# A change to a kernel

A Trainium2 kernel in raw Bass for eight cores. Each change is traced through the code before it is run; then its result is given, and at the end why.

## The inputs

From the reference program:

~~~python
kernel_name = 'mk_seq_preln_d1_jaxref_4096_e9c594'
~~~

The reference program's inputs, by name, type and shape, before any split over the cores:

~~~text
L0_attn_hidden_states: float32 [1, 8192, 4096]
L0_attn_Wq: float32 [4096, 4096]
L0_attn_Wk: float32 [4096, 1024]
L0_attn_Wv: float32 [4096, 1024]
L0_attn_Wo: float32 [4096, 4096]
L0_ffn_qw_gate: int32 [11008, 4096]
L0_ffn_qw_up: int32 [11008, 4096]
L0_ffn_qw_down: int32 [4096, 11008]
L0_ffn_s_gate: float32 [11008, 32]
L0_ffn_z_gate: float32 [11008, 32]
L0_ffn_s_up: float32 [11008, 32]
L0_ffn_z_up: float32 [11008, 32]
L0_ffn_s_down: float32 [4096, 86]
L0_ffn_z_down: float32 [4096, 86]
~~~

## The kernel

This version passes the check below. Parts that the changes do not touch are left out, as marked.

~~~python
import math
import numpy as np
import ml_dtypes
import concourse.bass as bass
import concourse.mybir as mybir
from concourse.bass_utils import run_bass_kernel_spmd
F32 = mybir.dt.float32
BF16 = mybir.dt.bfloat16
I32 = mybir.dt.int32
AF = mybir.ActivationFunctionType
ALU = mybir.AluOpType
AX = mybir.AxisListType
NCORES = 8
S = 8192
H = 4096
TOK = 1024
HALO = 512
LTOK = TOK + HALO
NHT = H // 128
NH = 32
NKV = 8
HD = 128
GQ = NH // NKV
II = 11008
NIT = II // 128
SCALE = 1.0 / math.sqrt(HD)
EPS = 1e-5
THETA = 10000.0
KB = 1024
SBUF_BASE = 16512
NEG = -1e30
NKVS = 2 * NKV
NSL = NKVS + NH + 32
NRING = NSL - 4
STEPS = [(s, c) for c in range(3) for s in range(3)]
STEPS += [(s, c) for s in range(3, NKVS) for c in range(3)]
NST = len(STEPS)
EV = [("t", t) for t in range(4)]
EV += [("s", 0), ("t", 4), ("s", 1), ("t", 5), ("s", 2), ("t", 6), ("t", 7)]
EV += [("s", 3), ("t", 8), ("s", 4), ("t", 9), ("s", 5), ("t", 10), ("t", 11)]
EV += [("s", i) for i in range(6, NST)]
NAS = NKV * 8 * GQ
FILL = [(tt, dt) for lo, hi in ((0, 16), (16, 28)) for tt in range(2) for dt in range(lo, hi)]
FILL += [(tt, dt) for tt in range(2, 6) for dt in range(28)]
FILL += [(tt, dt) for lo, hi in ((0, 8), (8, 28)) for tt in (6, 7) for dt in range(lo, hi)]
NPRE = 32
PT = [32, 32, 22]
P0 = [0, 32, 64]
DCH = [[(0, 16), (16, 32)], [(0, 16), (16, 32)], [(0, 16), (16, 22)]]
DSUB = [[(0, 32)], [(0, 32)], [(0, 16), (16, 20), (20, 22)]]
CW = 16 * 128
NQ = 4
NB = 5
WHERE = []
# ... lines 55 to 57 left out
NCH = len(WHERE)
def gu_chunk(j, c):
    r = min(j // 32, 2)
    return r * NHT * 2 + j * 4 + c
def dn_chunk(m, c):
    return sum(PT[:m // NHT + 1]) * 4 + m * 2 + c
def cv(buf, a, b):
    return buf.ap().rearrange("p (k i) -> p k i", i=128)[:, a:b, :]
def pt_bank(n):
    return n % 5 % 2
ROW_BUF = [(0, 1), (1, 1), (4, 1), (5, 1), (2, 1), (3, 1), (0, 2), (1, 2), (2, 2), (3, 2), (0, 3), (1, 3)]
def row_of(t):
    return HALO + t * 128 if t < 8 else (t - 8) * 128
def first_token(c):
    return (c + 1) % 3 * 512
def fill_at(u):
    return 13 * u // 2
def k_steps(n):
    return len([1 for s, _ in STEPS[:n] if s % 2 == 0])
def v_steps(n):
    return len([1 for s, _ in STEPS[:n] if s % 2 == 1])
def build_program():
    nc = bass.Bass("TRN2", target_bir_lowering=False)
    def dram_in(name, shape, dt):
        return nc.dram_tensor(name, list(shape), dt, kind="ExternalInput").ap()
    def sb(name, shape, dtype, off):
        return nc.alloc_sbuf_tensor_at(name, shape, dtype, offset=SBUF_BASE + int(off))
    def sem(name):
        return nc.alloc_semaphore(name)
    x0s = dram_in("x0s", [LTOK, H], F32)
# ... lines 88 to 96 left out
    y_t = nc.dram_tensor("y_t", [H, TOK], F32, kind="ExternalOutput").ap()
    scr_x1 = nc.dram_tensor("scr_x1", [TOK, H], BF16, kind="Internal").ap()
    scr_xt = nc.dram_tensor("scr_xt", [NHT, 128, 4, 256], BF16, kind="Internal").ap()
    scr_y = [nc.dram_tensor(f"scr_y{r}", [H, TOK], F32, kind="Internal").ap() for r in range(2)]
    OFF_C = 0
    OFF_M = 12 * KB
    OFF_A = 13.5 * KB
    OFF_SL = 77.5 * KB
    OFF_R = 149.5 * KB
    OFF_W = 181.5 * KB
    tabk = sb("tabk", [128, 2 * LTOK], F32, OFF_C)
    tabq = sb("tabq", [128, 2 * TOK], F32, OFF_C)
    masks = sb("masks", [128, 768], BF16, OFF_C + 8 * KB)
    diag = [sb(f"diag{i}", [128, 128], BF16, OFF_C + 10 * KB + i * 256) for i in range(4)]
    bst2 = sb("bst2", [128, 8 * 48], F32, OFF_C + 10.5 * KB)
    ident = sb("ident", [128, 128], BF16, OFF_M)
    c_zero = sb("c_zero", [128, 1], F32, OFF_M + 256)
    root0 = sb("root0", [128, 1], F32, OFF_M + 1120)
    c_mh = sb("c_mh", [128, 1], F32, OFF_M + 1152)
    c_eps = sb("c_eps", [128, 1], F32, OFF_M + 1088)
# ... lines 117 to 119 left out
    nmx = sb("nmx", [128, 4], F32, OFF_M + 992)
    ssum = sb("ssum", [128, 4], F32, OFF_M + 1024)
    rsum = sb("rsum", [128, 4], F32, OFF_M + 1056)
    xo = sb("xo", [128, NHT * TOK], BF16, OFF_A)
    x1 = sb("x1", [128, 8 * H], BF16, OFF_A)
    x0e = [sb(f"x0e{i}", [128, 512], F32, OFF_A + i * 8 * KB + 6 * KB) for i in range(8)]
    hT = sb("hT", [128, 32 * TOK], BF16, OFF_A)
    kT = [sb(f"kT{g}", [128, LTOK], BF16, OFF_SL + (g + 1) * 8 * KB) for g in range(NKV)]
    vB = [sb(f"vB{g}", [128, 12 * 128], BF16, OFF_SL + (g + 1) * 8 * KB + 3 * KB) for g in range(NKV)]
# ... lines 129 to 135 left out
    x0st += [sb(f"x0st{i + 2}", [128, H], F32, OFF_R + i * 16 * KB) for i in range(2)]
    x0st += [sb(f"x0st{i + 4}", [128, H], F32, OFF_A + 32 * KB + i * 16 * KB) for i in range(2)]
    rt2q = sb("rt2q", [128, 512], F32, OFF_SL + 70 * KB)
    x0c = [sb(f"x0c{i}", [128, 512], F32, OFF_SL + 64 * KB + i * 2 * KB) for i in range(4)]
    xh = sb("xh", [128, NHT * HALO], BF16, OFF_R)
    qT = [sb(f"qT{i}", [128, GQ * TOK], BF16, OFF_R + i * 8 * KB) for i in range(2)]
    probs = [sb(f"probs{i}", [128, 640], BF16, OFF_R + 16 * KB + i * 1280) for i in range(3)]
    pT = [sb(f"pT{i}", [128, 2560], BF16, OFF_R + 16 * KB + 3840 + i * 5 * KB) for i in range(2)]
    rt1q = sb("rt1q", [128, 512], F32, OFF_R + 16 * KB + 3840 + 10 * KB)
    wl = [sb(f"wl{i}", [128, H], BF16, OFF_R + i * 8 * KB) for i in range(4)]
    w = [sb(f"w{i}", [128, H], BF16, OFF_W + i * 8 * KB) for i in range(3)]
    o_qw = [OFF_W, OFF_W + 8 * KB, OFF_R, OFF_R + 8 * KB]
    o_wb = [OFF_W + 16 * KB] + [OFF_R + 16 * KB + i * 4 * KB for i in range(4)]
    qw = [sb(f"qw{i}", [128, CW], I32, o_qw[i]) for i in range(NQ)]
    qf = [sb(f"qf{i}", [128, CW], F32, o_qw[i]) for i in range(NQ)]
# ... lines 151 to 159 left out
    def psum(name, shape, dtype):
        return nc.psum_tensor(name, shape, dtype)
# ... lines 162 to 171 left out
        ps = [s0, s1]
        pr = [b0, b1]
# ... lines 174 to 202 left out
    v_k = sem("v_k")
    a_vt = sem("a_vt")
    t_vt = sem("t_vt")
    v_v = sem("v_v")
    t_q = sem("t_q")
    v_rq = sem("v_rq")
    v_q = sem("v_q")
    t_s = sem("t_s")
    v_mx = sem("v_mx")
    a_ex = sem("a_ex")
    v_rc = sem("v_rc")
    v_dg = sem("v_dg")
    t_tb = sem("t_tb")
    a_pe = sem("a_pe")
    t_pv = sem("t_pv")
    v_at = sem("v_at")
    x0_ld = [sem(f"x0_ld{i}") for i in range(4)]
    xe_ld = sem("xe_ld")
    t_po = sem("t_po")
    v_po = sem("v_po")
    t_wf = sem("t_wf")
    t_wo = sem("t_wo")
# ... lines 225 to 252 left out
    attnT3 = attnT.ap().rearrange("p (h t) -> p h t", t=TOK)
    def xn_dst(t, q):
        if t >= 8:
            return xh3[:, 8 * q:8 * q + 8, (t - 8) * 128:(t - 7) * 128]
        return xo4[:, t // 4, 8 * q:8 * q + 8, t % 4 * 128:(t % 4 + 1) * 128]
    def eight(buf):
        return buf.ap().rearrange("p (k t) -> p k t", t=128)
    def xn_chunk(ht, c):
        if c == 2:
            return xh[:, ht * HALO:(ht + 1) * HALO]
        return xo[:, (c * NHT + ht) * 512:(c * NHT + ht + 1) * 512]
    def load_gu_chunk(sync, n):
        r, _, tile, c = WHERE[n]
        j = P0[r] + tile
        if c == 0:
            sync.dma_start(szg[j % 2][:], szgu_in[j]).then_inc(sg_ld[j % 2], 16)
        sync.dma_start(qw[n % NQ][:], qgu_in[j, c // 2, :, (c % 2) * CW:(c % 2 + 1) * CW]
                       ).then_inc(qw_ld[n % NQ], 16)
    def sp_prog(sync):
        sync.dma_start(ident[:], id_in[:]).then_inc(i_ld, 16)
        for t in range(12):
            b = ROW_BUF[t][0]
            if t >= 6:
                sync.wait_ge(a_n, t - 5 if t < 8 else t - 3)
            if t == 0:
                sync.dma_start(x0st[b][:, 0:2048], x0s[row_of(t):row_of(t) + 128, 0:2048]
# ... lines 279 to 281 left out
                continue
            sync.dma_start(x0st[b][:], x0s[row_of(t):row_of(t) + 128, :]).then_inc(x_ld[b], 16)
            if t == 4:
                sync.dma_start(tabk[:], csk_in[:]).then_inc(k_ld, 16)
        sync.wait_ge(v_k, 3 * NKV)
        sync.dma_start(tabq[:], csq_in[:]).then_inc(q_ld, 16)
        sync.dma_start(masks[:], mk_in[:]).then_inc(q_ld, 16)
        sync.wait_ge(t_q, 2 * NH)
        for tt in range(8):
            sync.dma_start(x0e[tt][:], x0s[HALO + tt * 128:HALO + (tt + 1) * 128, 0:512]
                           ).then_inc(xe_ld, 16)
        sync.wait_ge(v_at, 64)
        for i in range(4):
            sync.dma_start(x0c[i][:], x0s[HALO + i * 128:HALO + (i + 1) * 128, 512:1024]
                           ).then_inc(x0_ld[i], 16)
        for i in range(64):
            oc, tt = i // 8, i % 8
            sync.wait_ge(v_o, i + 1)
            sync.dma_start(scr_x1[tt * 128:(tt + 1) * 128, oc * 512:(oc + 1) * 512],
                           x1[:, tt * H + oc * 512:tt * H + (oc + 1) * 512]
# ... lines 302 to 307 left out
            if i == 55:
                load_gu_chunk(sync, 0)
                load_gu_chunk(sync, 1)
        sync.wait_ge(t_o, 64)
        for n in range(2, NCH):
            r, down, tile, c = WHERE[n]
            if n >= NQ:
                sync.wait_ge(v_w, n - NQ + 1)
            if not down:
                j = P0[r] + tile
                if c == 0 and j >= 2:
                    sync.wait_ge(v_w, gu_chunk(j - 2, 3) + 1)
                load_gu_chunk(sync, n)
            else:
# ... lines 322 to 330 left out
    def row_transposes(tensor, t):
        tensor.wait_ge(a_n, t + 1)
        for q in range(4):
            if t >= 1 and q == 0:
                tensor.wait_ge(v_t, t)
            elif t >= 1:
                tensor.wait_ge(a_t, 3 * (t - 1) + q)
            for i in range(8):
                ht = 8 * q + i
                mm = tensor.transpose(ptr[q][:, i * 128:(i + 1) * 128],
                                      xnst[t % 2][:, ht * 128:(ht + 1) * 128], ident[:])
            mm.then_inc(t_t, 1)
    def kv_step(tensor, i):
# ... lines 344 to 352 left out
        for ht in range(NHT):
            mm = tensor.matmul(pkv[i % 3][:], w[s % 3][:, ht * 128:(ht + 1) * 128], xn_chunk(ht, c),
                               start=(ht == 0), stop=(ht == NHT - 1))
        mm.then_inc(t_kv, 1)
    def v_transposes(tensor, i):
        iv = v_steps(i)
        tensor.wait_ge(a_vt, iv + 1)
        if iv >= 1:
            tensor.wait_ge(v_v, iv)
        for b in range(4):
            mm = tensor.transpose(pvt[:, b * 128:(b + 1) * 128],
                                  vt[iv % 2][:, b * 128:(b + 1) * 128], ident[:])
        mm.then_inc(t_vt, 1)
    def q_part(tensor, e, lo, hi):
        k, h = e // 4, e // 8
        n = NKVS + h
        if e % 4 == 0 and lo == 0:
            if e % 8 == 0:
                tensor.wait_ge(w_ld[n % 3], 16 * (n // 3 + 1))
            if k >= 2:
                tensor.wait_ge(v_rq, 3 * (k - 1))
        for i in range(lo, hi):
            ht = 8 * (e % 4) + i
            mm = tensor.matmul(pq[k % 2][:], w[n % 3][:, ht * 128:(ht + 1) * 128],
                               xn_chunk(ht, k % 2), start=(ht == 0), stop=(ht == NHT - 1))
        if e % 4 == 3 and hi == 8:
            mm.then_inc(t_q, 1)
    def scores(tensor, s):
        g, qt, hh = s // 32, s // 4 % 8, s % 4
        tensor.wait_ge(v_q, 2 * (4 * g + hh) + qt // 4 + 1)
        if s >= 2:
            tensor.wait_ge(a_ex, s - 1)
        p = ps[s % 2]
        qq = qT[g % 2][:, hh * TOK + qt * 128:hh * TOK + (qt + 1) * 128]
        k0 = qt * 128
        wd = 128 if qt >= 4 else 128 * (4 - qt)
        m0 = 128 if qt >= 4 else 256
        tensor.matmul(p[:, 0:512], qq, kT[g][:, k0:k0 + 512], start=True, stop=False)
        tensor.matmul(p[:, 0:wd], ident[:], masks[:, m0:m0 + wd], start=False, stop=True)
        tensor.matmul(p[:, 512:640], qq, kT[g][:, k0 + 512:k0 + 640], start=True, stop=False)
        tensor.matmul(p[:, 512:640], ident[:], masks[:, 0:128],
                      start=False, stop=True).then_inc(t_s, 1)
    def p_transposes(tensor, s):
        tensor.wait_ge(v_dg, s + 1)
        for j in range(5):
            b = 5 * s + j
            idx, i = b // 20, b // 4 % 5
            if b % 4 == 0:
                if i >= 2:
                    tensor.wait_ge(a_pe, 5 * idx + i - 1)
                elif idx >= 1 and i == 0:
                    tensor.wait_ge(a_pe, 5 * idx)
                elif idx >= 1:
                    tensor.wait_ge(v_at, idx)
            tensor.matmul(pr[pt_bank(b // 4)][:, b % 4 * 128:(b % 4 + 1) * 128],
                          probs[s % 3][:, j * 128:(j + 1) * 128], diag[s % 4][:],
                          start=True, stop=True).then_inc(t_tb, 1)
    def attend(tensor, idx):
        g, qt = idx // 8, idx % 8
        tensor.wait_ge(a_pe, 5 * idx + 5)
        p4 = pT[idx % 2].ap().rearrange("p (h j q) -> p h j q", h=GQ, j=5)
        for j in range(5):
            mm = tensor.matmul(pr[1][:], vB[g][:, (qt + j) * 128:(qt + j + 1) * 128], p4[:, :, j, :],
                               start=(j == 0), stop=(j == 4))
        mm.then_inc(t_pv, 1)
    def wo_part(tensor, lo, hi):
        for i in range(lo, hi):
            tt, dt = FILL[i]
            if dt == 0 and tt < 2:
                tensor.wait_ge(v_at, 48)
                tensor.wait_ge(v_rq, 3 * (2 * NH - 1 + tt))
            elif dt == 0:
                tensor.wait_ge(v_po, tt - 1)
            n = NKVS + NH + dt // 8
            if tt == 0 and dt == 24:
                tensor.wait_ge(v_at, 56)
                tensor.wait_ge(wl_ld[0], 16)
            elif tt == 0 and dt % 8 == 0:
                tensor.wait_ge(w_ld[n % 3], 16 * (n // 3 + 1))
            buf = w[n % 3] if dt < 24 else wl[0]
            mm = tensor.matmul(pq[tt % 2][:], attnT[:, dt * TOK + tt * 128:dt * TOK + (tt + 1) * 128],
                               buf[:, dt % 8 * 512:(dt % 8 + 1) * 512],
                               start=(dt == 0), stop=(dt == 27))
            if dt == 27:
                mm.then_inc(t_po, 1)
            elif tt == 7 and dt == 7:
                mm.then_inc(t_wf, 1)
    def x1_transposes(tensor, tt):
        for q in range(4):
            tensor.wait_ge(a_n2 if q < 2 else v_n2, tt + 1)
            if tt == 7 and q >= 2:
                tensor.wait_ge(v_o, 64)
            elif tt >= 1:
                tensor.wait_ge(v_t2 if q % 2 == 0 else a_t2, 2 * (tt - 1) + q // 2 + 1)
            for i in range(8):
                ht = 8 * q + i
                mm = tensor.transpose(ptn[tt][q][:, i * 128:(i + 1) * 128],
                                      x1[:, tt * H + ht * 128:tt * H + (ht + 1) * 128], ident[:])
            mm.then_inc(t_t2, 1)
    def last_tile(tensor, pst):
        for hf in range(2):
            for k in range(PT[2]):
                n = NCH - 2 + k // 16
                mm = tensor.matmul(pst[:, hf * 512:(hf + 1) * 512],
                                   wb[n % NB][:, k % 16 * 128:(k % 16 + 1) * 128],
                                   hT[:, k * TOK + hf * 512:k * TOK + (hf + 1) * 512],
                                   start=(k == 0), stop=(k == PT[2] - 1))
            mm.then_inc(t_w, 1)
    def pe_prog(tensor):
        tensor.wait_ge(i_ld, 16)
# ... lines 463 to 478 left out
        for s in range(NAS):
            e = NPRE + s
            u = e - 8 * NH
            scores(tensor, s)
            if e < 8 * NH:
                q_part(tensor, e, 0, 4)
            else:
                wo_part(tensor, fill_at(u), fill_at(u) + 3)
            if s >= 5 and s % 4 == 1:
                attend(tensor, s // 4 - 1)
            elif s >= 1:
                p_transposes(tensor, s - 1)
            if e < 8 * NH:
                q_part(tensor, e, 4, 8)
            else:
                wo_part(tensor, fill_at(u) + 3, fill_at(u + 1))
            if s >= 5 and s % 4 == 1:
                p_transposes(tensor, s - 1)
        wo_part(tensor, fill_at(32), fill_at(32) + 6)
        p_transposes(tensor, NAS - 1)
        wo_part(tensor, fill_at(32) + 6, len(FILL))
        attend(tensor, NAS // 4 - 1)
        tensor.wait_ge(v_at, 64)
        for tt in range(8):
            if tt < 2:
                tensor.wait_ge(v_po, 7 + tt)
            for dt in range(28, NHT):
                mm = tensor.matmul(po[tt][:], attnT[:, dt * TOK + tt * 128:dt * TOK + (tt + 1) * 128],
                                   wl[0][:, dt % 8 * 512:(dt % 8 + 1) * 512],
                                   start=(dt == 28), stop=(dt == NHT - 1))
            mm.then_inc(t_o, 1)
        for oc in range(1, 7):
            for kq in range(4):
                n = NKVS + NH + 4 * oc + kq
                tensor.wait_ge(w_ld[(n - 1) % 3], 16 * ((n - 1) // 3 + 1))
                for tt in range(8):
# ... lines 515 to 522 left out
                    if kq == 3:
                        mm.then_inc(t_o, 1)
                    elif tt == 7:
                        mm.then_inc(t_wo, 1)
        for i in range(4):
            tensor.wait_ge(wl_ld[i], 32 if i == 0 else 16)
        for tt in range(8):
# ... lines 530 to 610 left out
    def row_evict(vector, t):
        vector.wait_ge(t_t, 4 * t + 1)
        if t == 8:
            vector.wait_ge(a_n, 10)
        vector.tensor_copy(xn_dst(t, 0), eight(ptr[0])).then_inc(v_t, 1)
    def k_evict(vector, i):
# ... lines 617 to 621 left out
        c0 = first_token(c)
        vector.tensor_tensor(rt1k[0:64, :], p[64:128, :], tabk[0:64, LTOK + c0:LTOK + c0 + 512],
                             ALU.mult).then_inc(v_rk, 1)
        vector.tensor_tensor(rt1k[64:128, :], p[0:64, :], tabk[64:128, LTOK + c0:LTOK + c0 + 512],
                             ALU.mult).then_inc(v_rk, 1)
        vector.tensor_tensor(rt2k[:, :], p[:, :], tabk[:, c0:c0 + 512], ALU.mult).then_inc(v_rk, 1)
        vector.wait_ge(v_rk, 3 * (n + 1))
        vector.tensor_tensor(kT[s // 2][:, c0:c0 + 512], rt2k[:, :], rt1k[:, :],
                             ALU.add).then_inc(v_k, 1)
    def v_evict(vector, i):
        s, c = STEPS[i]
        iv = v_steps(i)
        vector.wait_ge(t_vt, iv + 1)
        c0 = first_token(c)
        vector.tensor_copy(vB[s // 2][:, c0:c0 + 512], pvt[:, 0:512]).then_inc(v_v, 1)
    def q_rope(vector, k, part):
        h, ch = k // 2, k % 2
        c0 = ch * 512
        p = pq[k % 2]
        if part == 0:
            vector.wait_ge(t_q, k + 1)
            vector.wait_ge(v_q, k)
            vector.tensor_tensor(rt1q[0:64, :], p[64:128, :], tabq[0:64, TOK + c0:TOK + c0 + 512],
                                 ALU.mult).then_inc(v_rq, 1)
        elif part == 1:
            vector.tensor_tensor(rt1q[64:128, :], p[0:64, :], tabq[64:128, TOK + c0:TOK + c0 + 512],
                                 ALU.mult).then_inc(v_rq, 1)
        elif part == 2:
            vector.tensor_tensor(rt2q[:, :], p[:, :], tabq[:, c0:c0 + 512], ALU.mult).then_inc(v_rq, 1)
        else:
            vector.wait_ge(v_rq, 3 * (k + 1))
            if h >= 8:
                vector.wait_ge(t_s, 32 * (h // 4 - 1))
            col = h % 4 * TOK + c0
            vector.tensor_tensor(qT[h // 4 % 2][:, col:col + 512], rt2q[:, :], rt1q[:, :],
                                 ALU.add).then_inc(v_q, 1)
    def diagonal(vector, s):
        vector.wait_ge(a_ex, s + 1)
        if s >= 4:
            vector.wait_ge(t_tb, 5 * (s - 3))
        vector.reciprocal(rsum[:, s % 4:s % 4 + 1], ssum[:, s % 4:s % 4 + 1]).then_inc(v_rc, 1)
        vector.wait_ge(v_rc, s + 1)
        vector.tensor_scalar(diag[s % 4][:], ident[:], rsum[:, s % 4:s % 4 + 1], None,
                             ALU.mult).then_inc(v_dg, 1)
    def attn_evict(vector, idx):
        g, qt = idx // 8, idx % 8
        vector.wait_ge(t_pv, idx + 1)
        vector.tensor_copy(attnT3[:, g * GQ:(g + 1) * GQ, qt * 128:(qt + 1) * 128],
                           pr[1].ap().rearrange("p (h q) -> p h q", h=GQ)).then_inc(v_at, 1)
    def wo_evict(vector, tt):
        vector.wait_ge(t_po, tt + 1)
        if tt == 0:
            vector.wait_ge(xe_ld, 128)
        vector.tensor_tensor(x0e[tt][:], pq[tt % 2][:], x0e[tt][:], ALU.add).then_inc(v_po, 1)
    def x1_evict(vector, i):
        oc, tt = i // 8, i % 8
        blk = x1[:, tt * H + oc * 512:tt * H + (oc + 1) * 512]
        vector.wait_ge(t_o, i + 1)
        if oc >= 1:
            vector.wait_ge(x0_ld[i % 4], 16 * (i // 4 - 1))
        else:
            vector.wait_ge(v_po, tt + 1)
        vector.tensor_tensor(blk, po[tt if oc < 7 else tt % 2][:],
                             x0c[i % 4][:] if oc >= 1 else x0e[tt][:], ALU.add).then_inc(v_o, 1)
        vector.wait_ge(v_o, i + 1)
        vector.bn_stats(bst2[:, tt * 48 + oc * 6:tt * 48 + oc * 6 + 6], blk).then_inc(v_os, 1)
    def x1_stats(vector, tt):
        st = mv2[tt]
        vector.wait_ge(v_os, 56 + tt + 1)
        vector.bn_aggr(st[:, 0:2], bst2[:, tt * 48:(tt + 1) * 48]).then_inc(v_s2, 1)
    def x1_norm(vector, tt):
        st = mv2[tt]
        vector.wait_ge(a_sq, 1 + tt + 1)
        vector.reciprocal(st[:, 2:3], st[:, 2:3]).then_inc(v_s2, 1)
        vector.wait_ge(v_s2, 3 * tt + 2)
        vector.tensor_scalar(st[:, 3:4], st[:, 0:1], st[:, 2:3], -1.0,
                             ALU.mult, ALU.mult).then_inc(v_s2, 1)
        vector.wait_ge(v_s2, 3 * tt + 3)
        vector.wait_ge(x_st, 56 * 16)
        vector.wait_ge(xl_st[tt], 16)
        half = x1[:, tt * H + 2048:(tt + 1) * H]
        vector.tensor_scalar(half, half, st[:, 2:3], st[:, 3:4], ALU.mult, ALU.add).then_inc(v_n2, 1)
    def x2_evict(vector, tt):
        for q in (0, 2):
            vector.wait_ge(t_t2, 4 * tt + q + 1)
            vector.tensor_copy(x2nT3[:, 8 * q:8 * q + 8, tt * 128:(tt + 1) * 128],
                               eight(ptn[tt][q])).then_inc(v_t2, 1)
# ... lines 709 to 738 left out
    def dve_prog(vector):
# ... lines 740 to 756 left out
            if kind == "s" and i >= 2 and STEPS[i - 2][0] % 2 == 1:
                v_evict(vector, i - 2)
            late = [i] if kind == "s" else []
        v_evict(vector, NST - 2)
        vector.wait_ge(q_ld, 32)
        for k in range(NPRE // 4 - 1):
            for part in range(4):
                q_rope(vector, k, part)
            if k == 0:
                v_evict(vector, NST - 1)
        vector.wait_ge(i_ld, 16)
        for s in range(NAS):
            if s >= 1:
                diagonal(vector, s - 1)
            vector.wait_ge(t_s, s + 1)
            vector.tensor_reduce(nmx[:, s % 4:s % 4 + 1], ps[s % 2][:, 0:640],
                                 axis=AX.X, op=ALU.max, negate=True).then_inc(v_mx, 1)
            k = NPRE // 4 - 1 + s // 4
            if k < 2 * NH:
                q_rope(vector, k, s % 4)
            if s >= 5 and s % 4 == 1:
                attn_evict(vector, s // 4 - 1)
            u = NPRE + s - 8 * NH
            if u >= 1:
                for i in range(fill_at(u - 1), fill_at(u)):
                    if FILL[i][1] == 27:
                        wo_evict(vector, FILL[i][0])
        diagonal(vector, NAS - 1)
        wo_evict(vector, 6)
        wo_evict(vector, 7)
        attn_evict(vector, NAS // 4 - 1)
        for i in range(56):
            x1_evict(vector, i)
        for tt in range(8):
            if tt == 4:
                dequantize(vector, 0)
            x1_evict(vector, 56 + tt)
# ... lines 794 to 799 left out
        for n in range(1, NCH + NB):
            if n >= NCH + NB - 2:
# ... lines 802 to 808 left out
                vector.tensor_tensor(yo[m % 2][:, cols], pp[(NHT - 1) % 4][:, cols],
                                     yi[m % 2][:, cols], ALU.add).then_inc(v_y, 1)
            elif n >= NB:
                r, down, tile, c = WHERE[n - NB]
                if not down and c == 3:
# ... lines 814 to 816 left out
                    vector.tensor_tensor(hT[:, tile * TOK:(tile + 1) * TOK], sil[j % 2][:],
                                         pp[2 * (tile % 2) + 1][:], ALU.mult).then_inc(v_h, 1)
                    if r == 0:
                        vector.wait_ge(xr_ld[j % 2], (j // 2 + 1) * 16)
# ... lines 821 to 825 left out
                if down and c == 1:
# ... lines 827 to 833 left out
                    if r == 0:
                        vector.tensor_tensor(
                            yo[m % 2].ap().rearrange("p (t a i) -> p t a i", a=4, i=32),
                            pp[tile % 4].ap().rearrange("p (t a i) -> p t a i", a=4, i=32),
                            yib[m % 2].ap().rearrange("p (a t i) -> p t a i", a=4, i=32),
                            ALU.add).then_inc(v_y, 1)
                    else:
                        vector.tensor_tensor(yo[m % 2][:], pp[tile % 4][:], yi[m % 2][:],
                                             ALU.add).then_inc(v_y, 1)
            if n < NCH:
                dequantize(vector, n)
    def row_normalize(scalar, t):
        st = mv[t % 2]
        scalar.wait_ge(g_b, 3 * t + 3)
        if t >= 2:
            scalar.wait_ge(t_t, 4 * (t - 1))
        scalar.activation(xnst[t % 2][:], x0st[ROW_BUF[t][0]][:], AF.Identity, bias=st[:, 3:4],
                          scale=st[:, 2:3]).then_inc(a_n, 1)
    def xt_load(scalar, m):
        scalar.dma_start(xr[m % 2].ap().rearrange("p (t h) -> p t h", h=128),
                         scr_x1.rearrange("(t p) h -> p t h", p=128)[:, :, m * 128:(m + 1) * 128]
                         ).then_inc(xr_ld[m % 2], 16)
    def xt_store(scalar, m):
        scalar.wait_ge(v_xt, m + 1)
        for a in range(4):
            scalar.dma_start(scr_xt[m, :, a, :].rearrange("(b h) x -> h b x", b=4),
                             xq[m % 2][a * 32:(a + 1) * 32, :].rearrange("h (b x) -> h b x", b=4)
                             ).then_inc(xt_st[m % 2], 16)
    def act_prog(scalar):
        scalar.wait_ge(v_pre, 1)
        row_normalize(scalar, 0)
        late = None
        for kind, i in EV:
            if kind == "t":
                if i + 1 < 12 and i % 4 != 3:
# ... lines 869 to 871 left out
                for q in (1, 2, 3):
                    scalar.wait_ge(t_t, 4 * i + q + 1)
                    scalar.activation(xn_dst(i, q), eight(ptr[q]), AF.Copy).then_inc(a_t, 1)
                if i + 1 < 12 and i % 4 == 3:
                    row_normalize(scalar, i + 1)
            if late is not None:
                iv = v_steps(late)
                scalar.wait_ge(t_kv, late + 1)
                if iv >= 2:
                    scalar.wait_ge(t_vt, iv - 1)
                scalar.activation(vt[iv % 2][:], pkv[late % 3][:], AF.Copy).then_inc(a_vt, 1)
            late = i if kind == "s" and STEPS[i][0] % 2 == 1 else None
        iv = v_steps(late)
        scalar.wait_ge(t_kv, late + 1)
        scalar.wait_ge(t_vt, iv - 1)
        scalar.activation(vt[iv % 2][:], pkv[late % 3][:], AF.Copy).then_inc(a_vt, 1)
        nb = 0
        for s in range(NAS + 1):
            if s < NAS:
                scalar.wait_ge(v_mx, s + 1)
                if s >= 3:
                    scalar.wait_ge(t_tb, 5 * (s - 2))
                if s >= 4:
                    scalar.wait_ge(v_dg, s - 3)
                scalar.activation(probs[s % 3][:], ps[s % 2][:, 0:640], AF.Exp,
                                  bias=nmx[:, s % 4:s % 4 + 1],
                                  accum_out=ssum[:, s % 4:s % 4 + 1]).then_inc(a_ex, 1)
            while 4 * nb + 4 <= 5 * s:
                idx = nb // 5
                scalar.wait_ge(t_tb, 4 * nb + 4)
                if idx >= 2:
                    scalar.wait_ge(t_pv, idx - 1)
                scalar.activation(pT[idx % 2][:, nb % 5 * 512:(nb % 5 + 1) * 512], pr[pt_bank(nb)][:],
                                  AF.Copy).then_inc(a_pe, 1)
                nb += 1
        scalar.wait_ge(v_at, 64)
        scalar.activation(root0[:], c_zero[:], AF.Sqrt, bias=c_eps[:]).then_inc(a_sq, 1)
        scalar.wait_ge(x_st, 56 * 16)
        for tt in range(9):
            if tt < 8:
                scalar.wait_ge(v_s2, 3 * tt + 1)
                scalar.activation(mv2[tt][:, 2:3], mv2[tt][:, 1:2], AF.Sqrt,
                                  bias=c_eps[:]).then_inc(a_sq, 1)
            if tt >= 1:
                for q in (1, 3):
                    scalar.wait_ge(t_t2, 4 * (tt - 1) + q + 1)
                    scalar.activation(x2nT3[:, 8 * q:8 * q + 8, (tt - 1) * 128:tt * 128],
                                      eight(ptn[tt - 1][q]), AF.Copy).then_inc(a_t2, 1)
            if tt < 8:
                half = x1[:, tt * H:tt * H + 2048]
                scalar.wait_ge(v_s2, 3 * tt + 3)
                scalar.wait_ge(xl_st[tt], 16)
                scalar.activation(half, half, AF.Identity, bias=mv2[tt][:, 3:4],
                                  scale=mv2[tt][:, 2:3]).then_inc(a_n2, 1)
        xt_load(scalar, 0)
        xt_load(scalar, 1)
        for r in range(3):
            for tile in range(PT[r]):
# ... lines 930 to 935 left out
                scalar.activation(sil[j % 2][:], pp[2 * (tile % 2)][:], AF.Silu,
                                  bias=c_zero[:]).then_inc(a_si, 1)
                if r == 0 and tile >= 1:
                    xt_store(scalar, tile - 1)
# ... lines 940 to 968 left out
        for i in range(2):
            scalar.wait_ge(y_st[i], (3 * NHT // 2 + i) * 16)
    def row_scale(gpsimd, t):
        st = mv[t % 2]
        gpsimd.wait_ge(v_b, 2 * t + 2)
        gpsimd.tensor_tensor(st[:, 1:2], st[:, 1:2], c_eps[:], ALU.add).then_inc(g_b, 1)
        gpsimd.wait_ge(g_b, 3 * t + 1)
        gpsimd.tensor_tensor(st[:, 2:3], st[:, 1:2], c_mh[:], ALU.pow).then_inc(g_b, 1)
        gpsimd.wait_ge(g_b, 3 * t + 2)
        gpsimd.tensor_scalar(st[:, 3:4], st[:, 0:1], st[:, 2:3], -1.0,
                             ALU.mult, ALU.mult).then_inc(g_b, 1)
    def pool_prog(gpsimd):
        gpsimd.wait_ge(v_pre, 1)
        for t in range(12):
            row_scale(gpsimd, t)
            if t in (1, 2, 4):
                n = t // 2 if t > 1 else 0
                gpsimd.wait_ge(a_n, t)
                gpsimd.dma_start(w[n][:], w_in[n]).then_inc(w_ld[n], 16)
        for n in range(3, NSL):
            m = n - 3
            if n >= NRING:
                if n == NRING:
                    gpsimd.wait_ge(v_at, 64)
                    gpsimd.wait_ge(t_o, 8)
                gpsimd.dma_start(wl[n - NRING][:], w_in[n]).then_inc(wl_ld[n - NRING], 16)
                continue
            if n == NKVS + NH + 3:
                gpsimd.wait_ge(t_s, 32 * (NKV - 1))
                gpsimd.dma_start(wl[0][:], w_in[n]).then_inc(wl_ld[0], 16)
                continue
            slot = n if n < NKVS + NH + 3 else n - 1
            if m >= NKVS + NH + 4:
                oc, kq = (m - NKVS - NH) // 4, (m - NKVS - NH) % 4
                if kq < 3:
                    gpsimd.wait_ge(t_wo, 3 * oc + kq - 2)
                else:
                    gpsimd.wait_ge(t_o, 8 * oc + 8)
            elif n == NKVS + NH + 4:
                gpsimd.wait_ge(t_wf, 1)
            elif m >= NKVS + NH:
                gpsimd.wait_ge(t_po, 8)
            elif m >= NKVS:
                gpsimd.wait_ge(t_q, 2 * (m - NKVS) + 2)
            else:
                gpsimd.wait_ge(t_kv, STEPS.index((m, 2)) + 1)
            gpsimd.dma_start(w[slot % 3][:], w_in[n]).then_inc(w_ld[slot % 3], 16)
    with nc.Block() as block:
        block.sync(sp_prog)
        block.tensor(pe_prog)
        block.vector(dve_prog)
        block.scalar(act_prog)
        block.gpsimd(pool_prog)
    nc.finalize()
    return nc
_CACHE = {}
# ... lines 1025 to 1032 left out
    def cols(w):
        return w.reshape(NHT, 128, -1, 128).transpose(2, 1, 0, 3).reshape(-1, 128, H)
# ... lines 1035 to 1041 left out
    idx = np.concatenate([
        p[None, :] * 64 + np.arange(64)[:, None],
        8192 + p[None, :] * 16 + np.arange(16)[:, None],
        10240 + p[None, :] * 4 + np.arange(4)[:, None],
        10752 + p[None, :] * 2 + np.arange(2)[:, None]])
    runs = [p // 2, 64 + p // 8, 80 + p // 32, 84 + p // 64]
    def gu(q):
        q = np.asarray(q, dtype=np.int32)[idx.reshape(-1)].reshape(NIT, 128, 128, NHT)
        return q.transpose(0, 2, 3, 1).reshape(NIT, 128, NHT * 128)
    def gu_s(s):
        s = np.asarray(s, dtype=np.float32)[idx.reshape(-1)].reshape(NIT, 128, 32)
        return np.repeat(s.transpose(0, 2, 1), 4, axis=1)
# ... lines 1054 to 1067 left out
    ident = np.eye(128, dtype=np.float32).astype(ml_dtypes.bfloat16)
# ... lines 1069 to 1074 left out
        lo = c * TOK - HALO
# ... lines 1076 to 1098 left out
def kernel(**inputs):
    if "nc" not in _CACHE:
        _CACHE["nc"] = build_program()
    nc = _CACHE["nc"]
    in_maps = _host_inputs(inputs)
    res = run_bass_kernel_spmd(nc, in_maps, core_ids=list(range(NCORES)))
    parts = [np.asarray(res.results[c]["y_t"], dtype=np.float32).reshape(32, 128, TOK)
             .transpose(2, 1, 0).reshape(TOK, H) for c in range(NCORES)]
    return np.concatenate(parts, axis=0).reshape(1, S, H)
~~~

## The check

Each version is built for the chip and then run in the instruction-level simulator with its race detector on. The run must end, and the outputs must be finite and agree with the reference within bounds. A version can fail by a data race, a semaphore race, a deadlock, NaN or inf, wrong values, a read of memory that it has not written, or a refusal by the build. The simulator fills memory that was never written with NaN and refuses most reads of bytes that still belong to an earlier tile. The race detector takes semaphore waits and drains, with what follows from them, as order. Queue order serves between TensorE's matmuls and transposes, except in the row-tile case below; on another engine it does not order a compute instruction's write after an earlier compute instruction's read, whatever the distance. It also counts as data races, when nothing orders them, two engines on one PSUM bank and 32-partition quadrant, reads included; two matmuls from different row tiles of one tiling mode into one bank and quadrant; and two Pool instructions in which different Q7 cores both read or both write the same 16 partitions, the cores being counted from each operand's start partition. A wait on an engine's compute instruction covers its earlier compute instructions. Most reads of SBUF or PSUM bytes last written under another tensor's name are refused, padding included.

## Change 1, to the kernel above

~~~diff
--- before.py
+++ after.py
@@ -63,8 +63,6 @@
     return sum(PT[:m // NHT + 1]) * 4 + m * 2 + c
 def cv(buf, a, b):
     return buf.ap().rearrange("p (k i) -> p k i", i=128)[:, a:b, :]
-def pt_bank(n):
-    return n % 5 % 2
 ROW_BUF = [(0, 1), (1, 1), (4, 1), (5, 1), (2, 1), (3, 1), (0, 2), (1, 2), (2, 2), (3, 2), (0, 3), (1, 3)]
 def row_of(t):
     return HALO + t * 128 if t < 8 else (t - 8) * 128
@@ -107,7 +105,6 @@
     tabk = sb("tabk", [128, 2 * LTOK], F32, OFF_C)
     tabq = sb("tabq", [128, 2 * TOK], F32, OFF_C)
     masks = sb("masks", [128, 768], BF16, OFF_C + 8 * KB)
-    diag = [sb(f"diag{i}", [128, 128], BF16, OFF_C + 10 * KB + i * 256) for i in range(4)]
     bst2 = sb("bst2", [128, 8 * 48], F32, OFF_C + 10.5 * KB)
     ident = sb("ident", [128, 128], BF16, OFF_M)
     c_zero = sb("c_zero", [128, 1], F32, OFF_M + 256)
@@ -139,9 +136,10 @@
     x0c = [sb(f"x0c{i}", [128, 512], F32, OFF_SL + 64 * KB + i * 2 * KB) for i in range(4)]
     xh = sb("xh", [128, NHT * HALO], BF16, OFF_R)
     qT = [sb(f"qT{i}", [128, GQ * TOK], BF16, OFF_R + i * 8 * KB) for i in range(2)]
-    probs = [sb(f"probs{i}", [128, 640], BF16, OFF_R + 16 * KB + i * 1280) for i in range(3)]
-    pT = [sb(f"pT{i}", [128, 2560], BF16, OFF_R + 16 * KB + 3840 + i * 5 * KB) for i in range(2)]
-    rt1q = sb("rt1q", [128, 512], F32, OFF_R + 16 * KB + 3840 + 10 * KB)
+    probs = [sb(f"probs{i}", [128, 640], BF16, OFF_C + 9.5 * KB + i * 1280) for i in range(2)]
+    tq = [sb(f"tq{i}", [128, 1280], BF16, OFF_R + 16 * KB + i * 2560) for i in range(2)]
+    pT = [sb(f"pT{i}", [128, 2560], BF16, OFF_R + 21 * KB + i * 5 * KB) for i in range(2)]
+    rt1q = sb("rt1q", [128, 512], F32, OFF_W + 24 * KB)
     wl = [sb(f"wl{i}", [128, H], BF16, OFF_R + i * 8 * KB) for i in range(4)]
     w = [sb(f"w{i}", [128, H], BF16, OFF_W + i * 8 * KB) for i in range(3)]
     o_qw = [OFF_W, OFF_W + 8 * KB, OFF_R, OFF_R + 8 * KB]
@@ -206,16 +204,16 @@
     v_v = sem("v_v")
     t_q = sem("t_q")
     v_rq = sem("v_rq")
-    v_q = sem("v_q")
+    g_q = sem("g_q")
     t_s = sem("t_s")
     v_mx = sem("v_mx")
     a_ex = sem("a_ex")
     v_rc = sem("v_rc")
-    v_dg = sem("v_dg")
-    t_tb = sem("t_tb")
-    a_pe = sem("a_pe")
+    a_nm = sem("a_nm")
+    v_tb = sem("v_tb")
+    p_ld = [sem(f"p_ld{i}") for i in range(4)]
     t_pv = sem("t_pv")
-    v_at = sem("v_at")
+    a_at = sem("a_at")
     x0_ld = [sem(f"x0_ld{i}") for i in range(4)]
     xe_ld = sem("xe_ld")
     t_po = sem("t_po")
@@ -286,11 +284,23 @@
         sync.wait_ge(v_k, 3 * NKV)
         sync.dma_start(tabq[:], csq_in[:]).then_inc(q_ld, 16)
         sync.dma_start(masks[:], mk_in[:]).then_inc(q_ld, 16)
-        sync.wait_ge(t_q, 2 * NH)
-        for tt in range(8):
-            sync.dma_start(x0e[tt][:], x0s[HALO + tt * 128:HALO + (tt + 1) * 128, 0:512]
-                           ).then_inc(xe_ld, 16)
-        sync.wait_ge(v_at, 64)
+        for p in range(NAS // 2):
+            if p == (8 * NH - NPRE) // 2:
+                sync.wait_ge(t_q, 2 * NH)
+                for tt in range(8):
+                    sync.dma_start(x0e[tt][:], x0s[HALO + tt * 128:HALO + (tt + 1) * 128, 0:512]
+                                   ).then_inc(xe_ld, 16)
+            sync.wait_ge(v_tb, 2 * p + 2)
+            if p >= 4:
+                sync.wait_ge(t_pv, p // 2 - 1)
+            src = tq[p % 2].ap().rearrange("p (h b x) -> p h b x", h=2, b=4)
+            dst = pT[p // 2 % 2].ap().rearrange("p (h a x) -> p h a x", h=GQ, a=4)
+            h0 = p % 2 * 2
+            for a in range(4):
+                for b in range(4):
+                    sync.dma_start(dst[b * 32:(b + 1) * 32, h0:h0 + 2, a, :],
+                                   src[a * 32:(a + 1) * 32, :, b, :]).then_inc(p_ld[p % 4], 16)
+        sync.wait_ge(a_at, 64)
         for i in range(4):
             sync.dma_start(x0c[i][:], x0s[HALO + i * 128:HALO + (i + 1) * 128, 512:1024]
                            ).then_inc(x0_ld[i], 16)
@@ -379,7 +389,7 @@
             mm.then_inc(t_q, 1)
     def scores(tensor, s):
         g, qt, hh = s // 32, s // 4 % 8, s % 4
-        tensor.wait_ge(v_q, 2 * (4 * g + hh) + qt // 4 + 1)
+        tensor.wait_ge(g_q, 2 * (4 * g + hh) + qt // 4 + 1)
         if s >= 2:
             tensor.wait_ge(a_ex, s - 1)
         p = ps[s % 2]
@@ -392,40 +402,28 @@
         tensor.matmul(p[:, 512:640], qq, kT[g][:, k0 + 512:k0 + 640], start=True, stop=False)
         tensor.matmul(p[:, 512:640], ident[:], masks[:, 0:128],
                       start=False, stop=True).then_inc(t_s, 1)
-    def p_transposes(tensor, s):
-        tensor.wait_ge(v_dg, s + 1)
-        for j in range(5):
-            b = 5 * s + j
-            idx, i = b // 20, b // 4 % 5
-            if b % 4 == 0:
-                if i >= 2:
-                    tensor.wait_ge(a_pe, 5 * idx + i - 1)
-                elif idx >= 1 and i == 0:
-                    tensor.wait_ge(a_pe, 5 * idx)
-                elif idx >= 1:
-                    tensor.wait_ge(v_at, idx)
-            tensor.matmul(pr[pt_bank(b // 4)][:, b % 4 * 128:(b % 4 + 1) * 128],
-                          probs[s % 3][:, j * 128:(j + 1) * 128], diag[s % 4][:],
-                          start=True, stop=True).then_inc(t_tb, 1)
     def attend(tensor, idx):
         g, qt = idx // 8, idx % 8
-        tensor.wait_ge(a_pe, 5 * idx + 5)
-        p4 = pT[idx % 2].ap().rearrange("p (h j q) -> p h j q", h=GQ, j=5)
+        for p in (2 * idx, 2 * idx + 1):
+            tensor.wait_ge(p_ld[p % 4], 256 * (p // 4 + 1))
+        if idx >= 2:
+            tensor.wait_ge(a_at, idx - 1)
+        p5 = pT[idx % 2].ap().rearrange("p (h a j i) -> p h a j i", h=GQ, a=4, j=5)
         for j in range(5):
-            mm = tensor.matmul(pr[1][:], vB[g][:, (qt + j) * 128:(qt + j + 1) * 128], p4[:, :, j, :],
-                               start=(j == 0), stop=(j == 4))
+            mm = tensor.matmul(pr[idx % 2][:], vB[g][:, (qt + j) * 128:(qt + j + 1) * 128],
+                               p5[:, :, :, j, :], start=(j == 0), stop=(j == 4))
         mm.then_inc(t_pv, 1)
     def wo_part(tensor, lo, hi):
         for i in range(lo, hi):
             tt, dt = FILL[i]
             if dt == 0 and tt < 2:
-                tensor.wait_ge(v_at, 48)
+                tensor.wait_ge(a_at, 48)
                 tensor.wait_ge(v_rq, 3 * (2 * NH - 1 + tt))
             elif dt == 0:
                 tensor.wait_ge(v_po, tt - 1)
             n = NKVS + NH + dt // 8
             if tt == 0 and dt == 24:
-                tensor.wait_ge(v_at, 56)
+                tensor.wait_ge(a_at, 56)
                 tensor.wait_ge(wl_ld[0], 16)
             elif tt == 0 and dt % 8 == 0:
                 tensor.wait_ge(w_ld[n % 3], 16 * (n // 3 + 1))
@@ -484,21 +482,16 @@
                 q_part(tensor, e, 0, 4)
             else:
                 wo_part(tensor, fill_at(u), fill_at(u) + 3)
-            if s >= 5 and s % 4 == 1:
-                attend(tensor, s // 4 - 1)
-            elif s >= 1:
-                p_transposes(tensor, s - 1)
+            if s >= 10 and s % 4 == 2:
+                attend(tensor, s // 4 - 2)
             if e < 8 * NH:
                 q_part(tensor, e, 4, 8)
             else:
                 wo_part(tensor, fill_at(u) + 3, fill_at(u + 1))
-            if s >= 5 and s % 4 == 1:
-                p_transposes(tensor, s - 1)
-        wo_part(tensor, fill_at(32), fill_at(32) + 6)
-        p_transposes(tensor, NAS - 1)
-        wo_part(tensor, fill_at(32) + 6, len(FILL))
+        wo_part(tensor, fill_at(32), len(FILL))
+        attend(tensor, NAS // 4 - 2)
         attend(tensor, NAS // 4 - 1)
-        tensor.wait_ge(v_at, 64)
+        tensor.wait_ge(a_at, 64)
         for tt in range(8):
             if tt < 2:
                 tensor.wait_ge(v_po, 7 + tt)
@@ -640,7 +633,7 @@
         p = pq[k % 2]
         if part == 0:
             vector.wait_ge(t_q, k + 1)
-            vector.wait_ge(v_q, k)
+            vector.wait_ge(g_q, k)
             vector.tensor_tensor(rt1q[0:64, :], p[64:128, :], tabq[0:64, TOK + c0:TOK + c0 + 512],
                                  ALU.mult).then_inc(v_rq, 1)
         elif part == 1:
@@ -648,26 +641,20 @@
                                  ALU.mult).then_inc(v_rq, 1)
         elif part == 2:
             vector.tensor_tensor(rt2q[:, :], p[:, :], tabq[:, c0:c0 + 512], ALU.mult).then_inc(v_rq, 1)
-        else:
-            vector.wait_ge(v_rq, 3 * (k + 1))
-            if h >= 8:
-                vector.wait_ge(t_s, 32 * (h // 4 - 1))
-            col = h % 4 * TOK + c0
-            vector.tensor_tensor(qT[h // 4 % 2][:, col:col + 512], rt2q[:, :], rt1q[:, :],
-                                 ALU.add).then_inc(v_q, 1)
-    def diagonal(vector, s):
+    def reciprocal(vector, s):
         vector.wait_ge(a_ex, s + 1)
         if s >= 4:
-            vector.wait_ge(t_tb, 5 * (s - 3))
+            vector.wait_ge(a_nm, s - 3)
         vector.reciprocal(rsum[:, s % 4:s % 4 + 1], ssum[:, s % 4:s % 4 + 1]).then_inc(v_rc, 1)
-        vector.wait_ge(v_rc, s + 1)
-        vector.tensor_scalar(diag[s % 4][:], ident[:], rsum[:, s % 4:s % 4 + 1], None,
-                             ALU.mult).then_inc(v_dg, 1)
-    def attn_evict(vector, idx):
-        g, qt = idx // 8, idx % 8
-        vector.wait_ge(t_pv, idx + 1)
-        vector.tensor_copy(attnT3[:, g * GQ:(g + 1) * GQ, qt * 128:(qt + 1) * 128],
-                           pr[1].ap().rearrange("p (h q) -> p h q", h=GQ)).then_inc(v_at, 1)
+    def block_transpose(vector, s):
+        p = s // 2
+        vector.wait_ge(a_nm, s + 1)
+        if p >= 2 and s % 2 == 0:
+            vector.wait_ge(p_ld[(p - 2) % 4], 256 * ((p - 2) // 4 + 1))
+        col = s % 2 * 640
+        vector.transpose(tq[p % 2][:, col:col + 640].rearrange("p (b j i) -> p b j i", b=4, i=32),
+                         probs[s % 2].ap().rearrange("p (j b k) -> p b j k", j=5, k=32)
+                         ).then_inc(v_tb, 1)
     def wo_evict(vector, tt):
         vector.wait_ge(t_po, tt + 1)
         if tt == 0:
@@ -760,31 +747,29 @@
         v_evict(vector, NST - 2)
         vector.wait_ge(q_ld, 32)
         for k in range(NPRE // 4 - 1):
-            for part in range(4):
+            for part in range(3):
                 q_rope(vector, k, part)
             if k == 0:
                 v_evict(vector, NST - 1)
         vector.wait_ge(i_ld, 16)
         for s in range(NAS):
-            if s >= 1:
-                diagonal(vector, s - 1)
             vector.wait_ge(t_s, s + 1)
             vector.tensor_reduce(nmx[:, s % 4:s % 4 + 1], ps[s % 2][:, 0:640],
                                  axis=AX.X, op=ALU.max, negate=True).then_inc(v_mx, 1)
             k = NPRE // 4 - 1 + s // 4
-            if k < 2 * NH:
+            if k < 2 * NH and s % 4 < 3:
                 q_rope(vector, k, s % 4)
-            if s >= 5 and s % 4 == 1:
-                attn_evict(vector, s // 4 - 1)
+            if s >= 1:
+                block_transpose(vector, s - 1)
+            reciprocal(vector, s)
             u = NPRE + s - 8 * NH
             if u >= 1:
                 for i in range(fill_at(u - 1), fill_at(u)):
                     if FILL[i][1] == 27:
                         wo_evict(vector, FILL[i][0])
-        diagonal(vector, NAS - 1)
+        block_transpose(vector, NAS - 1)
         wo_evict(vector, 6)
         wo_evict(vector, 7)
-        attn_evict(vector, NAS // 4 - 1)
         for i in range(56):
             x1_evict(vector, i)
         for tt in range(8):
@@ -859,6 +844,12 @@
             scalar.dma_start(scr_xt[m, :, a, :].rearrange("(b h) x -> h b x", b=4),
                              xq[m % 2][a * 32:(a + 1) * 32, :].rearrange("h (b x) -> h b x", b=4)
                              ).then_inc(xt_st[m % 2], 16)
+    def attn_evict(scalar, idx):
+        g, qt = idx // 8, idx % 8
+        scalar.wait_ge(t_pv, idx + 1)
+        scalar.activation(attnT3[:, g * GQ:(g + 1) * GQ, qt * 128:(qt + 1) * 128],
+                          pr[idx % 2].ap().rearrange("p (h q) -> p h q", h=GQ),
+                          AF.Copy).then_inc(a_at, 1)
     def act_prog(scalar):
         scalar.wait_ge(v_pre, 1)
         row_normalize(scalar, 0)
@@ -885,26 +876,24 @@
         scalar.wait_ge(t_kv, late + 1)
         scalar.wait_ge(t_vt, iv - 1)
         scalar.activation(vt[iv % 2][:], pkv[late % 3][:], AF.Copy).then_inc(a_vt, 1)
-        nb = 0
-        for s in range(NAS + 1):
-            if s < NAS:
-                scalar.wait_ge(v_mx, s + 1)
-                if s >= 3:
-                    scalar.wait_ge(t_tb, 5 * (s - 2))
-                if s >= 4:
-                    scalar.wait_ge(v_dg, s - 3)
-                scalar.activation(probs[s % 3][:], ps[s % 2][:, 0:640], AF.Exp,
-                                  bias=nmx[:, s % 4:s % 4 + 1],
-                                  accum_out=ssum[:, s % 4:s % 4 + 1]).then_inc(a_ex, 1)
-            while 4 * nb + 4 <= 5 * s:
-                idx = nb // 5
-                scalar.wait_ge(t_tb, 4 * nb + 4)
-                if idx >= 2:
-                    scalar.wait_ge(t_pv, idx - 1)
-                scalar.activation(pT[idx % 2][:, nb % 5 * 512:(nb % 5 + 1) * 512], pr[pt_bank(nb)][:],
-                                  AF.Copy).then_inc(a_pe, 1)
-                nb += 1
-        scalar.wait_ge(v_at, 64)
+        for s in range(NAS):
+            scalar.wait_ge(v_mx, s + 1)
+            if s >= 2:
+                scalar.wait_ge(v_tb, s - 1)
+            if s >= 4:
+                scalar.wait_ge(v_rc, s - 3)
+            scalar.activation(probs[s % 2][:], ps[s % 2][:, 0:640], AF.Exp,
+                              bias=nmx[:, s % 4:s % 4 + 1],
+                              accum_out=ssum[:, s % 4:s % 4 + 1]).then_inc(a_ex, 1)
+            if s >= 11 and s % 4 == 3:
+                attn_evict(scalar, s // 4 - 2)
+            scalar.wait_ge(a_ex, s + 1)
+            scalar.wait_ge(v_rc, s + 1)
+            scalar.activation(probs[s % 2][:], probs[s % 2][:], AF.Identity, bias=c_zero[:],
+                              scale=rsum[:, s % 4:s % 4 + 1]).then_inc(a_nm, 1)
+        attn_evict(scalar, NAS // 4 - 2)
+        attn_evict(scalar, NAS // 4 - 1)
+        scalar.wait_ge(a_at, 64)
         scalar.activation(root0[:], c_zero[:], AF.Sqrt, bias=c_eps[:]).then_inc(a_sq, 1)
         scalar.wait_ge(x_st, 56 * 16)
         for tt in range(9):
@@ -977,6 +966,14 @@
         gpsimd.wait_ge(g_b, 3 * t + 2)
         gpsimd.tensor_scalar(st[:, 3:4], st[:, 0:1], st[:, 2:3], -1.0,
                              ALU.mult, ALU.mult).then_inc(g_b, 1)
+    def q_add(gpsimd, k):
+        h, ch = k // 2, k % 2
+        gpsimd.wait_ge(v_rq, 3 * (k + 1))
+        if h >= 8:
+            gpsimd.wait_ge(t_s, 32 * (h // 4 - 1))
+        col = h % 4 * TOK + ch * 512
+        gpsimd.tensor_tensor(qT[h // 4 % 2][:, col:col + 512], rt2q[:, :], rt1q[:, :],
+                             ALU.add).then_inc(g_q, 1)
     def pool_prog(gpsimd):
         gpsimd.wait_ge(v_pre, 1)
         for t in range(12):
@@ -989,7 +986,7 @@
             m = n - 3
             if n >= NRING:
                 if n == NRING:
-                    gpsimd.wait_ge(v_at, 64)
+                    gpsimd.wait_ge(a_at, 64)
                     gpsimd.wait_ge(t_o, 8)
                 gpsimd.dma_start(wl[n - NRING][:], w_in[n]).then_inc(wl_ld[n - NRING], 16)
                 continue
@@ -1009,10 +1006,13 @@
             elif m >= NKVS + NH:
                 gpsimd.wait_ge(t_po, 8)
             elif m >= NKVS:
+                q_add(gpsimd, 2 * (m - NKVS))
                 gpsimd.wait_ge(t_q, 2 * (m - NKVS) + 2)
             else:
                 gpsimd.wait_ge(t_kv, STEPS.index((m, 2)) + 1)
             gpsimd.dma_start(w[slot % 3][:], w_in[n]).then_inc(w_ld[slot % 3], 16)
+            if NKVS <= m < NKVS + NH:
+                q_add(gpsimd, 2 * (m - NKVS) + 1)
     with nc.Block() as block:
         block.sync(sp_prog)
         block.tensor(pe_prog)
~~~

### Trace

1. Hunks in order.
- `pt_bank` and `diag` go.
- `probs` becomes two buffers at OFF_C + 9.5 KB; new `tq` at OFF_R + 16 KB; `pT` moves to OFF_R + 21 KB; `rt1q` moves to OFF_W + 24 KB.
- Semaphores: `v_q`→`g_q`, `v_at`→`a_at`; `v_dg`, `t_tb`, `a_pe` go; `a_nm`, `v_tb`, `p_ld[4]` come.
- `sp_prog`: 128 rounds of 16 DMAs from `tq` to `pT`, with the `x0e` loads at round 112.
- PE: `p_transposes` removed; `attend` uses `pr[idx % 2]` and runs at `s % 4 == 2` with index `s // 4 - 2`; `wo_part` waits on `a_at`.
- DVE: `diagonal` becomes `reciprocal`; `block_transpose` added; the rope add and the attention eviction leave.
- ACT: normalizes `probs` in place and runs `attn_evict`.
- Pool: `q_add`, two per head, around the w loads.

2. Space. `rt1q` ends at 181.5 + 24 + 2 = 207.5 KB, which is 212480 bytes; with SBUF_BASE 16512 that is 228992. The Trainium skill's SBUF page gives 224 KiB per partition, 229376 bytes, so it fits by 384. `probs` occupies 9.5 to 12 KB, directly after `masks` (8 to 9.5). `tq` covers 16 to 21 KB of OFF_R, `pT` 21 to 31 KB, inside the 32 KB. Whatever else lies at OFF_W + 24 KB is in omitted lines and is not guessed at.

3. `probs` overlays `tabk` and, later, `bst2`. The first exp waits on `v_mx`, after DVE's `k_evict` reads. `bn_stats` into `bst2` follows `t_o`, behind `a_at` 64, `attend`, `p_ld` and `v_tb`. Both overlays are ordered.

4. Is the transpose layout right? The input view is `p b j k` of q rows, in 32x32 blocks: tq[32a+k, b, j, i] = probs[32a+i, 128j+32b+k]. The DMA sends partition group a, block b to partition group b, slot a: pT[32b+k, h, a, j, i]. `p5[:, :, :, j, :]` then runs over (h, a, i), that is h and q = 32a+i, 512 columns. The head is `h0 + s % 2` with `h0 = p % 2 * 2`, equal to `s % 4`. The DMA slices step partitions only in dim 0 and are [32, 2, 160] on both sides. Values agree.

5. ACT/DVE softmax loop. exp(s) waits `v_tb >= s-1`, so transpose(s-2) has read probs[s%2]. Normalization waits `a_ex` s+1 and `v_rc` s+1. reciprocal(s) waits `a_nm` s-3 before overwriting rsum[s%4], and exp(s) waits `v_rc` s-3 before ssum. For s=0: reduce, exp, reciprocal, normalize; for s=1 DVE runs transpose(0) on `a_nm` 1. No cycle here.

6. `p_ld` counts: 16 DMAs of 16 give 256 per round, and the waits use `256 * (p // 4 + 1)`. Can round p+4 fill round p's count? Transpose 2(p+2) waits for round p, and round p+4 needs a later transpose, so no. The `pT` reuse waits `t_pv >= p // 2 - 1`, i.e. attend(idx-2). The `tq` reuse waits for round p-2.

7. Pool. `q_add(k)` waits `v_rq` 3(k+1), and rope part 0 of k waits `g_q >= k`, so rt1q and rt2q are not overwritten early. m = 16..47 covers k = 0..63. For j=0: q_add(0), then `t_q` 2, the load, q_add(1). PE's k=1 matmul needs nothing from q_add(0). A middle head 16: q_add(32) waits `t_s` 96, while its rope comes in DVE loop s = 100. scores(19) wants `g_q` 8, from k=7, roped in DVE loops 0 to 2. All operands are SBUF, legal for GpSimd.

8. Attention steady state. attend(0) is in PE loop 10 and needs rounds 0 and 1, i.e. `v_tb` 4, reached in DVE loop 4. attn_evict(0) is in ACT loop 11, after exp(11). attend(2) in PE loop 18 wants `a_at` 1. The pr bank alternation is protected by that wait. Round 4 wants `t_pv` 1, from PE loop 10; transpose(12), in DVE loop 13, wants round 4. These trips proceed.

9. Does the later `attend` still meet the `a_at` waits in `wo_part`? The lag was: attend(idx) at s = 4·idx + 5; now s = 4·idx + 10. First wait: u=0, s=224, `a_at` 48. evict(47) is in ACT loop 199, so it is met.

10. Second wait: `if tt == 0 and dt == 24: tensor.wait_ge(a_at, 56)`. FILL holds tt 0 dt 0..15 at 0..15, tt 1 dt 0..15 at 16..31, then tt 0 dt 16..27 at 32..43. So (0, 24) is index 40. `fill_at(6)` = 78 // 2 = 39 and `fill_at(7)` = 91 // 2 = 45. Index 40 falls in u = 6, in the first call `wo_part(tensor, fill_at(u), fill_at(u) + 3)`, which covers 39, 40, 41. With u = e - 256 and e = 32 + s, u = 6 is s = 230.

11. Who brings `a_at` to 56? attn_evict(55), which waits `t_pv >= 56`, from attend(55). The PE line is `if s >= 10 and s % 4 == 2: attend(tensor, s // 4 - 2)`. 230 % 4 = 2 and 230 // 4 - 2 = 55. So attend(55) is in the same trip, s = 230, but printed after the first `wo_part`. PE stops in its own queue at index 40 on an increment that depends on a later instruction of that queue. Moreover evict(55) is issued in ACT loop 231, after exp(231), which needs scores(231), also behind the stalled wait.

12. Could another increment reach 56? `a_at` rises only in `attn_evict`, once per idx in order; idx 0..54 gives 55. In the version before, attend(55) was at s = 225 and its DVE eviction in loop 225, well ahead of s = 230, so the same wait was met. The deficit is exactly one and permanent. The other half of that wait, `wl_ld[0]`, follows `t_s` 224 and is satisfied.

13. Remaining places. The `x0e` branch at round 112 waits `t_q` 64, met by PE loop 223. The tail's attend(62), attend(63) and `a_at` 64 would be consistent if reached. `x0c` over rt2q follows `a_at` 64, behind scores that waited `g_q`.

14. Weighing: layout, slots and semaphore counts hold on the printed lines, and no race or illegal operand was found before s = 230. The PE wait for `a_at` 56 ahead of attend(55) is certain on every schedule, so the forecast is a hang, with DVE, ACT, Pool and SP stalled behind PE.

Verdict before the run: it deadlocks (chance of passing: 3 in 100).

### Result

The version deadlocked.

~~~text
DeadlockException: Deadlock detected!
simulate(): machine quiescent with 5 timeline(s) still parked — deadlock:
  Core 0: PE waits for ACT, ACT waits for DVE, DVE waits for PE.
  Core 0: PE is stuck at I-10434 (EventSemaphore, just before kernel.py:431): a_at (Sem145) is 55 and must be >= 56. ACT I-38958 (Activation, kernel.py:850) would add 1, but comes 5 instructions after I-38953, where ACT is stuck; 8 more instructions would add to it.
  Core 0: ACT is stuck at I-38953 (EventSemaphore, just before kernel.py:885): v_mx (Sem135) is 231 and must be >= 232. DVE I-32750 (TensorReduce, kernel.py:757) would add 1, but comes 1 instruction after I-32749, where DVE is stuck; 24 more instructions would add to it.
  Core 0: DVE is stuck at I-32749 (EventSemaphore, just before kernel.py:757): t_s (Sem134) is 231 and must be >= 232. PE I-10454 (Matmult, kernel.py:403) would add 1, but comes 20 instructions after I-10434, where PE is stuck; 24 more instructions would add to it.
  Core 0: PL is stuck at I-40480 (EventSemaphore, just before kernel.py:1013): t_wf (Sem153) is 0 and must be >= 1. PE I-10765 (Matmult, kernel.py:431) would add 1, but comes 331 instructions after I-10434, where PE is stuck.
  Core 0: SP is stuck at I-2244 (EventSemaphore, just before kernel.py:301): t_pv (Sem144) is 55 and must be >= 56. PE I-10445 (Matmult, kernel.py:413) would add 1, but comes 11 instructions after I-10434, where PE is stuck; 8 more instructions would add to it.
~~~

## Trying a fix

Steps 10 to 12 already found this: PE at I-10434 needs `a_at` 56 and has 55, while attend(55) and scores(231) lie behind it. The repair must wait only for the tile read: `dt` 24..27 at `tt` reads evict(48 + `tt`), hence `a_at` 49 + `tt` at each `dt == 24`.

~~~diff
--- before.py
+++ after.py
@@ -423,6 +423,7 @@
                 tensor.wait_ge(v_po, tt - 1)
             n = NKVS + NH + dt // 8
+            if dt == 24:
+                tensor.wait_ge(a_at, 49 + tt)
             if tt == 0 and dt == 24:
-                tensor.wait_ge(a_at, 56)
                 tensor.wait_ge(wl_ld[0], 16)
             elif tt == 0 and dt % 8 == 0:
~~~

At s = 230 the wait becomes 49, met by evict(48) in ACT loop 203. The largest, 56 for `tt` 7, falls in the tail at index 220, long after ACT loop 231. Every read of group 6 stays behind its own eviction, and groups 0 to 5 stay behind 48. The tail's attend(62) and attend(63) trace through. The remaining risk is a race or overlap the hang hid, above all `rt1q` at OFF_W + 24 KB beside left-out tensors. Chance of passing: 82 in 100.

The patched version passed the check.

The patched version passed the check and was not run on a chip. The pass confirms that the one-tile waits are met and that no race or overlap hid behind the hang in the simulator. The patch cures the fault: each `tt` still waits for its own group 6 eviction, and `a_at` 48 still covers groups 0 to 5. It adds no order beyond that and gives up no part of the change; `FILL` stays as it was. The try's "must" is too strict: reordering `FILL` so that the `dt` 24 work of `tt` 0 comes after attend(55) and scores(231) would also break this cycle.

## Why change 1 failed

The rule comes from the code and the message: a queue stops at its wait, so a count that a wait needs must not depend on a later instruction of the same queue, directly or through another engine. The Trainium skill names unsatisfiable waits as a cause of hangs and keeps matmuls in program order, so a chip would hang too (not run).

In the original kernel the same wait was safe because attend(55) ran at s = 225 and its DVE eviction in loop 225.

The trace in hindsight. The forecast of a hang was right. Steps 10 and 11 decided it, and they hold; the message also agrees with step 12's "idx 0..54 gives 55" and with SP and Pool stalled behind PE. Step 2 left open what omitted lines place at OFF_W + 24 KB. The patched version keeps that address and passes, which settles it for the simulator only; the same pass bears out the softmax, transpose and `q_add` traces of steps 4 to 8.

To carry over. When a change moves a producer such as `attend` or its eviction to later trips, recompute, for each wait on a count that it raises, in every queue on which the producer itself depends, the trip and the place within the trip of both wait and producer.
